# A change to a kernel

A Trainium2 kernel in raw Bass. Each change is traced through the code before it is run; then its result is given, and at the end why.

## The inputs

From the reference program:

~~~python
kernel_name = 'mk_gnn_preln_d2_gnn_r8_b230d1'
~~~

The reference program's inputs, by name, type and shape:

~~~text
x: float32 [6250, 256]
src: int32 [100000]
dst: int32 [100000]
edge_type_64: int32 [100000]
L0_gnn_w_in: float32 [256, 256]
L0_gnn_b_in: float32 [256]
L0_gnn_ln1_g: float32 [2, 256]
L0_gnn_ln1_b: float32 [2, 256]
L0_gnn_ln2_g: float32 [2, 256]
L0_gnn_ln2_b: float32 [2, 256]
L0_gnn_wq: float32 [2, 256, 256]
L0_gnn_bq: float32 [2, 256]
L0_gnn_wk: float32 [2, 256, 256]
L0_gnn_bk: float32 [2, 256]
L0_gnn_wv: float32 [2, 256, 256]
L0_gnn_bv: float32 [2, 256]
L0_gnn_wo: float32 [2, 256, 256]
L0_gnn_bo: float32 [2, 256]
L0_gnn_w1: float32 [2, 256, 1024]
L0_gnn_b1: float32 [2, 1024]
L0_gnn_w2: float32 [2, 1024, 256]
L0_gnn_b2: float32 [2, 256]
L1_gnn_query_emb: float32 [256]
L1_gnn_Wq: float32 [256, 256]
L1_gnn_bq: float32 [256]
L1_gnn_Wk: float32 [256, 256]
L1_gnn_bk: float32 [256]
L1_gnn_Wv: float32 [256, 256]
L1_gnn_bv: float32 [256]
L1_gnn_rel_w: float32 [64, 64]
L1_gnn_Wo: float32 [256, 256]
L1_gnn_bo: float32 [256]
L1_gnn_gamma: float32 [256]
L1_gnn_beta: float32 [256]
~~~

## The kernel

This version passes the check below. Parts that the changes do not touch are left out, as marked.

~~~python
from contextlib import ExitStack, nullcontext
import numpy as np
import concourse.bass as bass
from concourse import mybir
F32 = mybir.dt.float32
I32 = mybir.dt.int32
BF16 = mybir.dt.bfloat16
ALU = mybir.AluOpType
ACT = mybir.ActivationFunctionType
AX_X = mybir.AxisListType.X
P = 128
N = 6250
E = 100000
D = 256
F = 1024
NB = -(-N // P)
NPAD = NB * P
KD = D // P
KF = F // P
EP = -(-E // P)
EPAD = EP * P
CH = 4
CPS = 6
W = CH * CPS
KMAX = NB + E // W
HB = 17
NHB = EP // HB // 2
TYPES = 64
GROUPS = W * TYPES // 512
CLASSES = 64
SKIP = 8191
BIG = 3e38
EPS = 1e-5
# ... lines 34 to 39 stand in the diff
RING = 4
SETTLED = []
DEPTH = 3
SCATTER_LAG = 5
STORE_LAG = 5
def settle(eng):
    eng.sem_inc(SETTLED[0], 1)
class Steps:
    def __init__(self, eng, sem, base=0):
        self.eng, self.sem, self.base, self.n = eng, sem, base, 0
    def __call__(self, ins):
        self.n += 1
        ins.then_inc(self.sem, 1)
        self.eng.wait_ge(self.sem, self.base + self.n)
class Passed:
    def __init__(self, eng, semaphore, by=1):
        self.eng, self.semaphore, self.by = eng, semaphore, by
        self.count = eng.alloc_register()
        eng.reg_mov(self.count, 0)
    def wait(self):
        self.eng.reg_add(self.count, self.count, self.by)
        self.eng.wait_ge(self.semaphore, self.eng.snap(self.count, min_val=1))
def pick(eng, which, do, choices=(0, 1)):
    if isinstance(which, int):
# ... lines 64 to 69 left out
    with eng.If(which < choices[half]):
        pick(eng, which, do, choices[:half])
        eng.nop()
    with eng.Else():
        pick(eng, which, do, choices[half:])
        eng.nop()
def build(nc, x, src, dst, edge_type_64, w, out):
    with ExitStack() as ctx:
# ... lines 78 to 91 left out
        kv_dram = [dram(f"kv_dram{l}", [N, 2 * D]) for l in range(3)]
        rec_dram = [dram("rec_dram0", [NB, P, REC])] + [dram(f"rec_dram{l}", [NB, P, 4 * D]) for l in (1, 2)]
        kv = sb("kv", [P, 2 * W, 2 * D])
        arena = kv[:].rearrange("p a b -> p (a b)")
        used = [0]
        def carve(n, dt=F32, shape=None):
            words = n if dt != BF16 else -(-n // 2)
            view = arena[:, used[0]:used[0] + words].bitcast(dt)[:, 0:n]
            used[0] += words
            assert used[0] <= 2 * W * 2 * D
            return view
        ident = sb("ident", [P, P])
# ... lines 104 to 138 left out
        rec_out = sb("rec_out", [P, OUT_RING, REC])
        scatter_to = sb("scatter_to", [P, RING], I32)
        idx = sb("idx", [P, 2, W], I32)
        meta = sb("meta", [P, META_RING, 2 * W])
# ... lines 143 to 148 left out
        prod = sb("prod", [P, D])
# ... lines 150 to 172 left out
        ps_acc = pb("ps_acc", [P, 512])
# ... lines 174 to 187 left out
        EW = EP + W
# ... lines 189 to 202 left out
        before = carve(CLASSES * NB)
# ... lines 204 to 241 left out
        def bias_load(at, row):
            return bias_rest[:, at:at + D], row.rearrange("(a n) -> a n", a=1).broadcast_to([3, D])
# ... lines 244 to 272 left out
        with nc.Block() as block:
            @block.sync
            def _(sp):
# ... lines 276 to 282 left out
                with sp.Fori(0, NHB) as i:
# ... lines 284 to 309 left out
            def _(act):
                act.wait_ge(t_ld_edges, 32)
                settle(act)
                with act.Fori(0, NHB) as i:
                    for u in range(2):
                        with act.If(i >= 1):
                            act.wait_ge(t_winst[u], 16 * i)
                            settle(act)
                        for n in range(2):
                            at = edge_i[:, bass.ds(n * EW + (i * 2 + u) * HB, 1)]
                            at = bass.AP(tensor=at.tensor, offset=at.offset, ap=[at.ap[0], [1, HB], [1, W]])
                            ins = nc.scalar.copy(window_sb[u][:, :, n * W:(n + 1) * W], at)
                        ins.then_inc(t_win, 1)
            @block.tensor
            def _(pe):
# ... lines 325 to 327 left out
                with pe.Fori(0, NHB) as i:
                    for u in range(2):
                        pe.wait_ge(t_oh, i * 2 + u + 2)
                        for t in range(HB):
                            mm = nc.tensor.matmul(ps_w[:, 0:NB], oh_lo[u][:, t, :], oh_hi[u][:, t, :], start=False,
                                                  stop=False, skip_group_check=True)
                        mm.then_inc(t_hist, 1)
# ... lines 335 to 346 left out
                nc.tensor.transpose(ps_t[0:NB, 0, :], deg_rank, ident[:]).then_inc(t_degT, 1)
            @block.vector
            def _(dve):
# ... lines 350 to 363 left out
                nc.vector.tensor_scalar(ident[:], iota_f[:], part_f[:], None, ALU.is_equal)
# ... lines 365 to 374 left out
                counted = Passed(dve, t_hist)
                with dve.Fori(0, NHB) as i:
                    for u in range(2):
                        with dve.If(i >= 1):
                            counted.wait()
                            settle(dve)
                        at = bass.ds((i * 2 + u) * HB, HB)
                        nc.vector.tensor_tensor(
                            oh_lo[u], iota_b.unsqueeze(1).broadcast_to([P, HB, P]),
                            lo_b[:, at].unsqueeze(2).broadcast_to([P, HB, P]), ALU.is_equal)
                        nc.vector.tensor_tensor(
                            oh_hi[u], iota_b[:, 0:NB].unsqueeze(1).broadcast_to([P, HB, NB]),
                            hi_b[:, at].unsqueeze(2).broadcast_to([P, HB, NB]), ALU.is_equal).then_inc(t_oh, 1)
# ... lines 388 to 440 left out
                ceil_div(b0[:, 2:3], b0[:, 0:1], CH)
                ceil_div(b0[:, 3:4], b0[:, 2:3], CPS)
                step(nc.vector.tensor_scalar(b0[:, 4:5], b0[:, 3:4], -1.0, -float(CPS), ALU.add, ALU.mult))
# ... lines 444 to 457 left out
        class Blocks:
            def __init__(self, eng):
                self.eng = eng
                self.chunks = eng.alloc_register()
                self.rounds = eng.alloc_register()
                eng.reg_mov(self.chunks, 0)
                eng.reg_mov(self.rounds, 0)
            def next(self, b):
                def word(c, lo, hi):
                    sl = slice(2 * b + c, 2 * b + c + 1) if isinstance(b, int) else bass.ds(2 * b + c, 1)
                    return self.eng.value_load(block_row[0:1, sl], min_val=lo, max_val=hi)
                last, earlier = word(0, 1, CPS), word(1, 0, KMAX)
                before = [self.eng.snap(reg, min_val=0, max_val=most)
                          for reg, most in ((self.chunks, KMAX * CPS), (self.rounds, KMAX))]
                self.eng.reg_add(self.chunks, self.chunks, earlier * CPS + last)
                self.eng.reg_add(self.rounds, self.rounds, earlier + 1)
                return last, before[0], earlier, before[1]
        def round_number(k):
            return nc.s_assert_within(k, 0, KMAX - 1, skip_runtime_bounds_check_because="a block has a round per W edges of its fullest node at most")
        def behind(b, lag):
            return nc.s_assert_within(b - lag, 0, NB - 1 - lag, skip_runtime_bounds_check_because="runs only where b is at least the lag")
        def one(parity):
            return slice(parity, parity + 1) if isinstance(parity, int) else bass.ds(parity, 1)
# ... lines 481 to 493 left out
        def transposes(to, of, done):
            for c in range(KD):
                mm = nc.tensor.transpose(to[:, c, :], of[:, c * P:(c + 1) * P], ident[:])
            mm.then_inc(done, 1)
        def bias(to, at):
            nc.tensor.matmul(to, ones_rows[:], bias_parts[:, at:at + to.shape[-1]], start=True, stop=False)
        def project(to, ofT, wt, at, cols=(0, D)):
            a, z = cols
            bias(to, at + a)
            for c in range(KD):
                mm = nc.tensor.matmul(to, ofT[:, c, :], wt[:, c, a:z], start=False, stop=(c == KD - 1))
            return mm
# ... lines 506 to 527 left out
        def exists(b):
            return not isinstance(b, int) or 0 <= b < NB
        with nc.Block() as block:
            @block.sync
            def _(sp):
                blocks = Blocks(sp)
                with sp.Fori(0, NB) as b:
                    _, _, earlier, before_b = blocks.next(b)
                    with sp.Fori(0, earlier + 1) as j:
                        k = round_number(before_b + j)
                        sp.wait_ge(p_slot, k + 1)
                        sp.dma_start(slot_index[bass.ds(k, 1)].rearrange("a p w -> p (a w)"),
                                     flat(idx[:, one(k % 2), :])).then_inc(p_slotst, 16)
                        sp.dma_start(slot_meta[bass.ds(k, 1)].rearrange("a p w -> p (a w)"),
                                     flat(meta[:, one(k % 2), :])).then_inc(p_slotst, 16)
# ... lines 543 to 545 left out
            def _(pool):
                def gather_x(b):
                    def do(u):
                        pool.indirect_dma_start(
                            rec_in[:, u, AT_X:AT_X + D], None, x,
                            bass.IndirectOffsetOnAxis(ap=scatter_to[:, u:u + 1], axis=0),
                            bounds_check=N - 1, oob_is_err=False).then_inc(p_x[u % 2], 16)
# ... lines 553 to 555 left out
                def scatter_kv(b):
                    def do(u):
                        pool.indirect_dma_start(
                            kv_dram[0], bass.IndirectOffsetOnAxis(ap=scatter_to[:, u:u + 1], axis=0),
                            rec_in[:, u, AT_K:AT_K + 2 * D], None, bounds_check=N - 1,
                            oob_is_err=False).then_inc(p_kvst[u % 2], 16)
# ... lines 562 to 564 left out
                def gather_windows(k):
                    def do(u):
                        pool.indirect_dma_start(
                            window[:, u, :], None, windows, bass.IndirectOffsetOnAxis(ap=window_at[:, u:u + 1], axis=0),
                            bounds_check=EPAD - 1, oob_is_err=False).then_inc(p_win, 16)
# ... lines 570 to 572 left out
                def iteration(b):
# ... lines 574 to 578 left out
                    with pool.Fori(0, earlier + 1) as j:
                        gather_windows(before_b + j + 1)
                    pool.nop()
# ... lines 582 to 584 left out
                iteration(0)
                iteration(1)
                with pool.Fori(2, NB - 1) as b:
                    iteration(b)
                iteration(NB - 1)
# ... lines 590 to 594 left out
                pool.wait_ge(p_win, pool.snap(blocks.rounds, min_val=1) * 16 + 16)
                settle(pool)
            @block.vector
            def _(dve):
                def number_nodes(b):
                    if not isinstance(b, int) or b >= RING:
# ... lines 601 to 626 left out
                def slots(b, earlier, before_b):
                    with dve.Fori(0, earlier + 1) as j:
# ... lines 629 to 632 left out
                        with dve.If(j < earlier):
# ... lines 634 to 636 left out
                        with dve.Else():
# ... lines 638 to 640 left out
                        with dve.If(k >= 2):
                            stored.wait()
                            settle(dve)
                        m = flat(meta[:, one(k % 2), :])
# ... lines 645 to 651 left out
                        nc.vector.tensor_scalar(flat(idx[:, one(k % 2), :]), index_f[:], float(SKIP), None,
# ... lines 653 to 655 left out
                    dve.nop()
                def iteration(b):
# ... lines 658 to 670 left out
                    if exists(b):
                        slots(b, earlier, before_b)
                        if not isinstance(b, int) or b < 2 * W:
                            nc.vector.tensor_copy(kv[:, one(b), :].rearrange("p a (z d) -> p (a z) d", d=D),
                                                  zeros_b[:].unsqueeze(1).broadcast_to([P, 2, D]))
                stored = Passed(dve, p_slotst, 32)
# ... lines 677 to 680 left out
                for b in range(RING - 1):
                    iteration(b)
                with dve.Fori(RING - 1, NB - 1) as b:
                    iteration(b)
                iteration(NB - 1)
                iteration(NB)
            @block.scalar
            def _(act):
                def record(b):
# ... lines 690 to 693 left out
                    if not isinstance(b, int) or b:
# ... lines 695 to 697 left out
                def iteration(b):
# ... lines 699 to 722 left out
                iteration(0)
                iteration(1)
                with act.Fori(2, NB) as b:
                    iteration(b)
                iteration(NB)
# ... lines 728 to 730 left out
            def _(pe):
                def iteration(b):
# ... lines 733 to 736 left out
                        pe.wait_ge(p_xnb, b)
                        transposes(ps_t2, xnb, p_tb)
                    if exists(b):
                        pe.wait_ge(p_taT, b + 1)
                        project(ps_w[:, 0:D], xnaT, w_in, B_IN).then_inc(p_h, 1)
                    if exists(b - 1):
                        pe.wait_ge(p_tbT, b)
                        if not isinstance(b, int) or b >= 2:
                            pe.wait_ge(p_rec, b - 1)
                            settle(pe)
                        project_qkv(0, xnbT, p_qkv)
                iteration(0)
                iteration(1)
# ... lines 750 to 760 stand in the diff
            H = HEADS[l]
            DH = D // H
            scale = 1.0 / float(np.sqrt(DH))
            typed = l == 2
            by_rec = 32 if l == 1 else 16
            kept = AT_K if l == 0 else AT_V
            s = dict(between, **{name: sem(f"l{l}_{name}") for name in moved_by_dma})
            if l:
                with nc.Block() as block:
# ... lines 770 to 776 stand in the diff
            chunks = kv[:].rearrange("p (r s) d -> p r s d", s=CH)
            def last_round(counts):
                last, chunks_before, earlier, rounds_before = counts
                return (round_number(rounds_before + earlier), chunks_before + earlier * CPS, last)
            def iterate(eng, iteration, peeled=DEPTH):
                whole = NB - 1 if typed else NB
                for b in range(peeled):
                    iteration(b)
                with eng.Fori(peeled, whole) as b:
                    iteration(b)
                for b in range(whole, NB + DEPTH):
                    iteration(b)
            def last_block(b):
                return isinstance(b, int) and b == NB - 1
            def next_round(k):
                return round_number(k + 1)
            def earlier_rounds(eng, counts, do):
                _, chunks_before, earlier, rounds_before = counts
                with eng.If(earlier > 0):
                    with eng.Fori(0, earlier) as j:
                        do(round_number(rounds_before + j), chunks_before + j * CPS, CPS)
                    eng.nop()
            with nc.Block() as block:
                @block.sync
                def _(sp):
# ... lines 802 to 812 stand in the diff
                            settle(sp)
                        sp.dma_start(flat(idx[:, one(k % 2), :]),
                                     slot_index[bass.ds(k, 1)].rearrange("a p w -> p (a w)")).then_inc(s["idx"], 16)
                        with sp.If(k >= META_RING):
                            scored.wait()
                            settle(sp)
                        with sp.If(k >= 1):
                            sp.wait_ge(s["meta"], 16 * k)
                            settle(sp)
                        sp.dma_start(flat(meta[:, one(k % META_RING), :]),
                                     slot_meta[bass.ds(k, 1)].rearrange("a p w -> p (a w)")).then_inc(s["meta"], 16)
                    def load_record(b):
                        def load(a, z, of):
                            sp.dma_start(flat(rec_in[:, one(b % RING), a:z]), of).then_inc(s["rec"], 16)
                        with sp.If(b >= RING):
                            released.wait()
                            settle(sp)
                        with sp.If(b >= 1):
                            sp.wait_ge(s["rec"], by_rec * b)
# ... lines 832 to 841 left out
                    with sp.Fori(0, NB) as b:
# ... lines 843 to 845 left out
                        with sp.If(earlier > 0):
                            with sp.Fori(0, earlier) as j:
                                load_slots(round_number(rounds_before + j + 1))
                            sp.nop()
                @block.gpsimd
                def _(pool):
                    summed, recorded = Passed(pool, s["summed"]), Passed(pool, s["recq"])
                    scattered, stored = Passed(pool, s["scat"], 16), Passed(pool, s["recst"], 16)
                    def scatter(b):
                        def do(u):
                            if typed:
# ... lines 857 to 859 left out
                            pool.indirect_dma_start(
                                to, bass.IndirectOffsetOnAxis(ap=scatter_to[:, u:u + 1], axis=0), of, None,
                                bounds_check=N - 1, oob_is_err=False).then_inc(s["scat"], 16)
                        recorded.wait()
                        settle(pool)
                        with pool.If(b >= 1) if not isinstance(b, int) else nullcontext():
                            scattered.wait()
                            settle(pool)
                        pick(pool, b % OUT_RING, do, range(OUT_RING))
                        if typed:
                            return
                        with pool.If(b >= 1) if not isinstance(b, int) else nullcontext():
                            stored.wait()
                            settle(pool)
                        pool.dma_start(rec_dram[l + 1][one(b)].rearrange("a p n -> p (a n)"),
# ... lines 875 to 888 stand in the diff
                                gather(c)
                            pool.nop()
                    blocks = Blocks(pool)
                    with pool.Fori(0, NB) as b:
                        counts = blocks.next(b)
# ... lines 894 to 902 stand in the diff
                        with pool.If(b >= SCATTER_LAG):
                            scatter(behind(b, SCATTER_LAG))
                            pool.nop()
                    for b in range(NB - SCATTER_LAG, NB):
                        scatter(b)
                    scattered.wait()
                    settle(pool)
                    if not typed:
                        stored.wait()
                        settle(pool)
                @block.vector
                def _(dve):
                    def chunk_of(k, c, z):
# ... lines 916 to 932 stand in the diff
                                at, at, rel_of(k, c).unsqueeze(2).broadcast_to([P, CH, H, DH]),
                                ALU.add).then_inc(s["relk"], 1)
                        def products(c):
                            if typed:
                                dve.wait_ge(s["relk"], chunk0 + c + 1)
                            at = chunk_of(k, c, 0)
# ... lines 939 to 966 stand in the diff
                    def rel_of(k, c):
                        at = slice(c * CH * TYPES, (c + 1) * CH * TYPES) if isinstance(c, int) else bass.ds(
# ... lines 969 to 974 stand in the diff
                        step(nc.vector.tensor_tensor(smw[:, 0:W * H].rearrange("p (s h) -> p s h", h=H),
                                                     scw.rearrange("p (s h) -> p s h", h=H), cap, ALU.min))
                        step(nc.vector.tensor_reduce(mrun[:, 0:H], smw.rearrange("p (s h) -> p h s", h=H), AX_X,
                                                     ALU.max))
                        view = smw.rearrange("p (s h) -> p s h", h=H)
                        nc.vector.tensor_tensor(view, view, mrun[:, 0:H].unsqueeze(1).broadcast_to([P, W + 1, H]),
                                                ALU.subtract).then_inc(s["to_exp"], 1)
                    def rescale(step, b, k):
                        dve.wait_ge(s["exped"], k + 1)
                        dve.wait_ge(s["acc"], k + b + 1)
                        alpha = exw[:, W * H:]
                        step(nc.vector.tensor_tensor(
                            acc_scaled[:].rearrange("p (h d) -> p h d", h=H), acc[:].rearrange("p (h d) -> p h d", h=H),
                            alpha.unsqueeze(2).broadcast_to([P, H, DH]), ALU.mult))
                        step(nc.vector.tensor_tensor(alpha, alpha, zrun[:, 0:H], ALU.mult))
                        nc.vector.tensor_reduce(zrun[:, 0:H], exw.rearrange("p (s h) -> p h s", h=H), AX_X,
                                                ALU.add).then_inc(s["scaled"], 1)
                    def weigh(k, chunk0, filled):
                        with dve.Fori(0, filled) as c:
                            at = chunk_of(k, c, 1).rearrange("p s (h d) -> p s h d", h=H)
                            wt = exw[:, bass.ds(c * (CH * H), CH * H)].rearrange("p (s h) -> p s h", h=H)
                            nc.vector.tensor_tensor(at, at, wt.unsqueeze(3).broadcast_to([P, CH, H, DH]),
                                                    ALU.mult).then_inc(s["weighted"], 1)
                        dve.nop()
                    def start(b):
                        dve.wait_ge(s["rec"], by_rec * (b + 1))
                        r = rec_in[:, one(b % RING), :]
                        step = Steps(dve, s["start"], b * (1 if typed else 2))
                        if typed:
                            nc.vector.memset(mrun[:], -1e37)
                            step(nc.vector.memset(zrun[:], 0.0))
                        else:
                            nc.vector.memset(zrun[:], 1.0)
                            step(nc.vector.tensor_tensor(prod[:], flat(r[:, :, AT_Q:AT_Q + D]), flat(r[:, :, AT_K:AT_K + D]), ALU.mult))
                            step(nc.vector.tensor_reduce(mrun[:, 0:H], prod[:].rearrange("p (h d) -> p h d", h=H),
                                                         AX_X, ALU.add))
                    def weight_sums(b, k):
                        step = Steps(dve, s["norm"], b * 2)
                        dve.wait_ge(s["scaled"], k + 1)
                        if typed:
# ... lines 1015 to 1019 left out
                    def finish(b, rounds):
# ... lines 1021 to 1024 left out
                        if typed:
                            ins.then_inc(s["mixed"], 1)
                            dve.wait_ge(s["mixed"], b + 1)
                            ins = nc.vector.scalar_tensor_tensor(
                                out=agg[:], in0=flat(rec_in[:, one(b % RING), AT_V:AT_V + D]), scalar=no_edge[:, one(b)],
                                in1=agg[:], op0=ALU.mult, op1=ALU.add)
                        ins.then_inc(s["agg"], 1)
                    def residual(b):
                        step = Steps(dve, s["residual"], b * 2)
                        dve.wait_ge(s["w"], b + 1)
                        step(nc.vector.tensor_tensor(h1[:], flat(rec_in[:, one(b % RING), AT_H:AT_H + D]),
                                                     ps_t2_w[:, D:2 * D],
                                                     ALU.add))
                        stats(step, 0, h1[:], s["var1"])
                    def second(b):
                        step = Steps(dve, s["second"], b * (1 if typed else 2))
# ... lines 1041 to 1050 stand in the diff
                            step(nc.vector.tensor_tensor(xna[:], xna[:], gamma[:], ALU.mult))
                            nc.vector.tensor_tensor(xnb[:], beta[:], x_in, ALU.add).then_inc(s["outx"], 1)
                            dve.wait_ge(s["outx"], b + 1)
                            nc.vector.tensor_tensor(flat(to[:, :, 0:D]), xna[:], xnb[:], ALU.add).then_inc(s["recq"], 1)
                            return
                        dve.wait_ge(s["f2"], b + 1)
                        if l == 0:
                            h = flat(to[:, :, AT_H:AT_H + D])
                            step(nc.vector.tensor_tensor(h, h1[:], ps_w[:, D:2 * D], ALU.add))
                            stats(step, 1, h, s["var2"])
                        else:
                            step(nc.vector.tensor_tensor(h1[:], h1[:], ps_w[:, D:2 * D], ALU.add))
                            x1 = flat(to[:, :, AT_X:AT_X + D])
# ... lines 1064 to 1072 left out
                    def iteration(b):
# ... lines 1074 to 1076 left out
                        if exists(b):
                            counts = blocks.next(b)
                            k, chunk0, filled = last_round(counts)
# ... lines 1080 to 1083 left out
                            def whole(k, chunk0, filled):
                                extra = Steps(dve, s["round"], dve.snap(extras, min_val=0))
                                scores(b, k, chunk0, filled)
                                maxima(extra, k, chunk0, filled)
                                rescale(extra, b, k)
                                weigh(k, chunk0, filled)
                                dve.reg_add(extras, extras, 4)
                            late = exists(b - 1)
                            earlier = counts[2]
                            if late:
                                settle(dve)
                                with dve.If(earlier > 0):
# ... lines 1096 to 1099 left out
                            def finish_late():
                                settle(dve)
                                with dve.If(earlier == 0):
                                    finish_last()
                            scores(b, k, chunk0, filled, finish_late if late else lambda: None)
                            second_part()
                            maxima(last, k, chunk0, filled)
                        else:
                            if exists(b - 1):
                                finish(b - 1, dve.snap(blocks.rounds, min_val=1))
                            second_part()
                        if exists(b - 1):
                            residual(b - 1)
                        if exists(b):
                            rescale(last, b, k)
                        if exists(b - 2) and not typed:
                            scales2(b - 2)
                        if exists(b - 1):
                            scales1(b - 1)
# ... lines 1119 to 1131 stand in the diff
                        act.wait_ge(s["summed"], k + 1)
                        nc.scalar.copy(acc[:], ps_acc[:, 0:D]).then_inc(s["acc"], 1)
                    def turn_sums(b):
                        act.wait_ge(s["aggT"], b + 1)
                        nc.scalar.copy(aggT[:], ps_t).then_inc(s["aggTs"], 1)
                    def exp_round(k):
                        act.wait_ge(s["to_exp"], k + 1)
                        nc.scalar.activation(exw, smw, ACT.Exp, scale=scale).then_inc(s["exped"], 1)
                    def relation_rows(k):
                        act.wait_ge(s["meta"], 16 * (k + 1))
                        settle(act)
                        nc.scalar.copy(types[:], flat(meta[:, one(k % META_RING), W:2 * W])).then_inc(s["types"], 1)
                        act.wait_ge(s["typesT"], k + 1)
                        nc.scalar.copy(typesT, ps_types).then_inc(s["typesTs"], 1)
                        def away(g):
                            act.wait_ge(s["pairs"], k * GROUPS + g + 1)
                            nc.scalar.activation(onehotT[:, g, :], ps_pairs[g], ACT.Abs,
                                                 bias=minus_type[:]).then_inc(s["away"], 1)
# ... lines 1150 to 1163 left out
                    def start(b):
                        act.wait_ge(s["rec"], by_rec * (b + 1))
                        if not isinstance(b, int) or b:
                            act.wait_ge(s["agg"], b)
                            settle(act)
                        if typed:
# ... lines 1170 to 1187 left out
                    def normed2(b):
                        to = rec_out[:, one(b % OUT_RING), :]
# ... lines 1190 to 1208 left out
                    def record(b):
                        to = rec_out[:, one(b % OUT_RING), :]
# ... lines 1211 to 1213 left out
                    def iteration(b):
                        if exists(b - 2) and not typed:
                            feed_forward(b - 2)
                        if exists(b - 3) and not typed:
                            turn_normed(b - 3)
                        if exists(b - 2) and not typed:
                            hidden(b - 2)
                        if exists(b):
                            counts = blocks.next(b)
                            k, chunk0, filled = last_round(counts)
                            start(b)
                        if exists(b - 1):
                            turn_sums(b - 1)
                        if exists(b):
                            def whole(k, chunk0, filled):
                                if typed:
                                    relation_rows(next_round(k))
                                exp_round(k)
                                sum_out(k)
                            earlier_rounds(act, counts, whole)
                            if typed and not last_block(b):
                                relation_rows(next_round(k))
                            exp_round(k)
                        if exists(b - 2) and not typed:
                            act.wait_ge(s["var2"], b - 1)
                            deviation(1, s["sd2"])
                        if exists(b - 1):
                            act.wait_ge(s["var1"], b)
                            deviation(0, s["sd1"])
                        if exists(b - 2) and not typed:
                            normed2(b - 2)
                        if exists(b - 1):
                            normed1(b - 1)
                        if exists(b - 3) and not typed:
                            record(b - 3)
                        if exists(b):
                            sum_out(k)
                    blocks = Blocks(act)
                    if typed:
                        relation_rows(0)
                    iterate(act, iteration)
                @block.tensor
                def _(pe):
                    def sums(k, chunk0, filled):
                        pe.wait_ge(s["scaled"], k + 1)
                        nc.tensor.matmul(ps_acc[:, 0:D], ident[:], acc_scaled[:], start=True, stop=False,
                                         skip_group_check=True)
                        with pe.Fori(0, filled) as c:
# ... lines 1262 to 1269 stand in the diff
                        pe.wait_ge(s["types"], k + 1)
                        nc.tensor.transpose(ps_types, types[:], ident_b[:]).then_inc(s["typesT"], 1)
                        if not isinstance(k, int):
                            pe.wait_ge(s["relrow"], GROUPS * k)
                        pe.wait_ge(s["typesTs"], k + 1)
                        for g in range(GROUPS):
                            for pair in range(4):
                                at = (g * 4 + pair) * P
                                mm = nc.tensor.matmul(ps_pairs[g][:, pair * P:(pair + 1) * P], select[:, at:at + P],
                                                      typesT, start=True, stop=True)
                            mm.then_inc(s["pairs"], 1)
                        for g in range(GROUPS):
                            pe.wait_ge(s["onehot"], k * GROUPS + g + 1)
                            for pair in range(4):
                                for part in range(3):
                                    mm = nc.tensor.matmul(ps_rel[g][:, pair * P:(pair + 1) * P],
                                                          onehotT[:, g, pair * P:(pair + 1) * P], rel_part[:, part, :],
                                                          start=(part == 0), stop=(part == 2))
                            mm.then_inc(s["relp"], 1)
# ... lines 1289 to 1297 left out
                    def feed_forward(b):
                        pe.wait_ge(s["xTs1"], b + 1)
                        if l == 1:
                            pe.wait_ge(s["wload"], 32)
                            settle(pe)
                        for f in range(KF):
                            to = ps_big[:, f // 4, (f % 4) * P:(f % 4 + 1) * P]
                            for c in range(KD):
                                mm = nc.tensor.matmul(to, w_1[:, c, f * P:(f + 1) * P], xnaT[:, c, :],
                                                      start=(c == 0), stop=(c == KD - 1))
                            if f % 4 == 3:
                                mm.then_inc(s["f1"], 1)
                    def feed_out(b):
                        to = ps_w[:, D:2 * D]
                        bias(to, B_2 + l * D)
                        for f in range(KF):
                            pe.wait_ge(s["g"], b * KF + f + 1)
                            mm = nc.tensor.matmul(to, gT[:, f, :], w_2[:, f, :], start=False, stop=(f == KF - 1))
                        mm.then_inc(s["f2"], 1)
# ... lines 1317 to 1319 left out
                    def next_qkv(b):
                        pe.wait_ge(s["xTs2"], b + 1)
                        if not isinstance(b, int) or b:
# ... lines 1323 to 1325 left out
                    def iteration(b):
                        if exists(b - 2) and not typed:
                            turn_hidden(b - 2)
                        if exists(b - 3) and not typed:
                            turn_normed(b - 3)
                        if exists(b - 2) and not typed:
# ... lines 1332 to 1334 left out
                        if exists(b - 2) and not typed:
                            feed_out(b - 2)
                        if exists(b - 3) and not typed:
                            pe.wait_ge(s["xTs2"], b - 2)
                            settle(pe)
                        if exists(b - 1):
                            project_sums(b - 1)
                        if exists(b - 3) and not typed:
                            next_qkv(b - 3)
                        if exists(b):
                            counts = blocks.next(b)
                            k, chunk0, filled = last_round(counts)
                            def whole(k, chunk0, filled):
                                if typed:
                                    relation_rows(next_round(k))
                                sums(k, chunk0, filled)
                            earlier_rounds(pe, counts, whole)
# ... lines 1352 to 1357 stand in the diff
                    iterate(pe, iteration)
        return locals()
_WEIGHTS = [
    "L0_gnn_w_in", "L0_gnn_b_in", "L0_gnn_ln1_g", "L0_gnn_ln1_b", "L0_gnn_ln2_g", "L0_gnn_ln2_b", "L0_gnn_wq",
    "L0_gnn_bq", "L0_gnn_wk", "L0_gnn_bk", "L0_gnn_wv", "L0_gnn_bv", "L0_gnn_wo", "L0_gnn_bo", "L0_gnn_w1",
    "L0_gnn_b1", "L0_gnn_w2", "L0_gnn_b2", "L1_gnn_query_emb", "L1_gnn_Wq", "L1_gnn_bq", "L1_gnn_Wk", "L1_gnn_bk",
    "L1_gnn_Wv", "L1_gnn_bv", "L1_gnn_rel_w", "L1_gnn_Wo", "L1_gnn_bo", "L1_gnn_gamma", "L1_gnn_beta",
]
def kernel(**inputs):
    import concourse.bacc as bacc
    from concourse.bass_utils import run_bass_kernel_spmd
    nc = bacc.Bacc("TRN2", target_bir_lowering=False, num_devices=1)
    arrays, aps = {}, {}
# ... lines 1371 to 1383 left out
    out = nc.dram_tensor("out", (N, D), F32, kind="ExternalOutput").ap()
# ... lines 1385 to 1387 left out
~~~

## The check

Each version is built for the chip and then run in the instruction-level simulator with its race detector on. The run must end, and the outputs must be finite and agree with the reference within bounds. A version can fail by a data race, a semaphore race, a deadlock, NaN or inf, wrong values, a read of memory that it has not written, or a refusal by the build. The simulator fills memory that was never written with NaN and refuses most reads of bytes that still belong to an earlier tile.

## Change 1, to the kernel above

~~~diff
--- before.py
+++ after.py
@@ -34,6 +34,8 @@
 REC = 5 * D
 AT_K, AT_V, AT_Q, AT_H, AT_X = (n * D for n in range(5))
 OUT_RING = 3
+LANDED = 16 * CH
+BESIDE = 2
 META_RING = 4
 assert EP == HB * NHB * 2 and NB == 49
 HEADS = [8, 8, 4]
@@ -750,11 +752,11 @@
                 with pe.Fori(2, NB) as b:
                     iteration(b)
                 iteration(NB)
-        moved_by_dma = ("idx", "meta", "kv0", "kv1", "rec", "recst", "scat", "wload")
+        moved_by_dma = ("idx", "meta", *(f"kv{c}" for c in range(CPS)), "rec", "recst", "scat", "wload")
         between = {name: sem(name) for name in (
             "mul", "score", "relk", "to_exp", "exped", "scaled", "weighted", "summed", "acc", "agg", "round", "start",
             "norm", "residual", "second", "scale1", "scale2", "aggT", "aggTs", "w", "var1", "sd1", "var2", "sd2", "rs1", "xn1", "xT1", "xTs1", "f1", "g", "f2", "rs2", "xn2", "xT2", "xTs2", "qkv", "recq", "types", "typesT", "typesTs", "pairs", "away", "onehot", "relp", "relrow", "outx", "mixed", "last",
-            "arrived")}
+            "used", "taken")}
         numbers = sorted(handle.num for handle in between.values())
         assert numbers[-1] - numbers[0] == len(numbers) - 1
         for l in range(3):
@@ -770,7 +772,7 @@
                     @block.gpsimd
                     def _(pool):
                         pool.sem_clear(range(numbers[0], numbers[-1] + 1))
-            kv_sem = [s["kv0"], s["kv1"]]
+            kv_sem = [s[f"kv{c}"] for c in range(CPS)]
             scw = sc[:, 0:W * H]
             smw = sm[:, 0:(W + 1) * H]
             exw = ex[:, 0:(W + 1) * H]
@@ -802,11 +804,11 @@
                     if l == 1:
                         sp.dma_start(w_1, w["L0_gnn_w1"][1].rearrange("(c p) n -> p c n", p=P)).then_inc(s["wload"], 16)
                         sp.dma_start(w_2, w["L0_gnn_w2"][1].rearrange("(c p) n -> p c n", p=P)).then_inc(s["wload"], 16)
-                    arrived, scored = Passed(sp, s["arrived"]), Passed(sp, s["scaled"])
+                    looked_up, scored = Passed(sp, s["to_exp"]), Passed(sp, s["scaled"])
                     released = Passed(sp, s["outx" if l else "var1"])
                     def load_slots(k):
                         with sp.If(k >= 2):
-                            arrived.wait()
+                            looked_up.wait()
                             settle(sp)
                         with sp.If(k >= 1):
                             sp.wait_ge(s["idx"], 16 * k)
@@ -875,14 +877,17 @@
                                        flat(rec_out[:, one(b % OUT_RING), kept:kept + 4 * D])).then_inc(s["recst"], 16)
                     def gather_round(u, k, filled):
                         def gather(c):
+                            pool.wait_ge(s["used"], k * CPS + c + 1)
+                            settle(pool)
+                            pool.wait_ge(s["taken"], k * CPS + c + 1)
+                            settle(pool)
                             for slot in range(c * CH, (c + 1) * CH):
                                 pool.indirect_dma_start(
                                     kv[:, u * W + slot, :], None, kv_dram[l],
                                     bass.IndirectOffsetOnAxis(ap=idx[:, u, slot:slot + 1], axis=0),
-                                    bounds_check=N - 1, oob_is_err=False).then_inc(kv_sem[u], 16)
-                        gather(0)
-                        for c in range(1, CPS):
-                            if isinstance(filled, int):
+                                    bounds_check=N - 1, oob_is_err=False).then_inc(kv_sem[c], 16)
+                        for c in range(CPS):
+                            if c == 0 or isinstance(filled, int):
                                 gather(c)
                                 continue
                             with pool.If(filled > c):
@@ -894,9 +899,6 @@
                         def gathers(k, _, filled):
                             pool.wait_ge(s["idx"], 16 * (k + 1))
                             settle(pool)
-                            with pool.If(k >= 2):
-                                summed.wait()
-                                settle(pool)
                             pick(pool, k % 2, lambda u: gather_round(u, k, filled))
                         earlier_rounds(pool, counts, gathers)
                         gathers(*last_round(counts))
@@ -916,17 +918,12 @@
                         return chunks[:, one((k % 2) * CPS + c), :, z * D:(z + 1) * D].rearrange("p a s d -> p (a s) d")
                     def scores(b, k, chunk0, filled, meanwhile=lambda: None):
                         q = flat(rec_in[:, one(b % RING), AT_Q:AT_Q + D]).unsqueeze(1).broadcast_to([P, CH, D])
-                        for u in range(2):
-                            dve.reg_add(sent[u], sent[u], ((k + 1 + u) % 2) * (filled * (16 * CH)))
-                        for u in range(2):
-                            dve.wait_ge(kv_sem[u], dve.snap(sent[u], min_val=0))
-                            settle(dve)
-                        nc.vector.memset(prod[:, 0:1], 0.0).then_inc(s["arrived"], 1)
                         if typed:
                             dve.wait_ge(s["relrow"], GROUPS * (k + 1))
                             settle(dve)
-                        else:
-                            dve.wait_ge(s["meta"], 16 * (k + 1))
+                        def landed(c):
+                            landings[c].wait()
+                            dve.sem_inc(s["taken"], 1)
                         def add_relation(c):
                             at = chunk_of(k, c, 0).rearrange("p s (h d) -> p s h d", h=H)
                             nc.vector.tensor_tensor(
@@ -939,28 +936,36 @@
                             nc.vector.tensor_tensor(at, at, q, ALU.mult).then_inc(s["mul"], 1)
                         def head_sums(c):
                             dve.wait_ge(s["mul"], chunk0 + c + 1)
-                            if typed:
-                                settle(dve)
+                            settle(dve)
                             nc.vector.tensor_reduce(
                                 scw[:, slice(c * CH * H, (c + 1) * CH * H) if isinstance(c, int) else
                                     bass.ds(c * (CH * H), CH * H)].rearrange("p (s h) -> p s h", h=H),
                                 chunk_of(k, c, 0).rearrange("p s (h d) -> p s h d", h=H), AX_X,
                                 ALU.add).then_inc(s["score"], 1)
-                        if typed:
-                            add_relation(0)
-                        else:
-                            products(0)
-                        meanwhile()
-                        settle(dve)
-                        with dve.If(filled > 1) if not isinstance(filled, int) else nullcontext():
-                            with dve.Fori(1, filled) as c:
-                                if typed:
+                        def next_chunk(c):
+                            landed(c)
+                            if typed:
+                                if c:
                                     products(c - 1)
-                                    add_relation(c)
-                                else:
-                                    products(c)
+                                add_relation(c)
+                            else:
+                                products(c)
+                            if c:
                                 head_sums(c - 1)
-                            dve.nop()
+                        next_chunk(0)
+                        for c in range(1, CPS):
+                            if isinstance(filled, int):
+                                next_chunk(c)
+                            else:
+                                with dve.If(filled > c):
+                                    next_chunk(c)
+                                    dve.nop()
+                                with dve.Else():
+                                    dve.sem_inc(s["taken"], 1)
+                                    dve.nop()
+                            if c == BESIDE:
+                                meanwhile()
+                                settle(dve)
                         if typed:
                             products(filled - 1)
                         head_sums(filled - 1)
@@ -969,6 +974,8 @@
                             c * (CH * TYPES), CH * TYPES)
                         return rel_rows[:, one(k % 2), at].rearrange("p a (s d) -> p (a s) d", d=TYPES)
                     def maxima(step, k, chunk0, filled):
+                        dve.wait_ge(s["meta"], 16 * (k + 1))
+                        settle(dve)
                         dve.wait_ge(s["score"], chunk0 + filled)
                         cap = flat(meta[:, one(k % META_RING), 0:W]).unsqueeze(2).broadcast_to([P, W, H])
                         nc.vector.tensor_copy(smw[:, W * H:], mrun[:, 0:H])
@@ -1041,10 +1048,13 @@
                         x_in = flat(rec_in[:, one(b % RING), AT_X:AT_X + D])
                         to = rec_out[:, one(b % OUT_RING), :]
                         if not isinstance(b, int) or b >= OUT_RING:
-                            scattered.wait()
-                            if not typed:
-                                stored.wait()
-                            settle(dve)
+                            with nullcontext() if isinstance(b, int) else dve.If(b >= OUT_RING):
+                                scattered.wait()
+                                settle(dve)
+                                if not typed:
+                                    stored.wait()
+                                    settle(dve)
+                                dve.nop()
                         nc.vector.tensor_copy(scatter_to[:, one(b % OUT_RING)], flat(node_rank[:, one(b), 0:1]))
                         if typed:
                             dve.wait_ge(s["xn1"], b + 1)
@@ -1119,13 +1129,13 @@
                         if exists(b):
                             weigh(k, chunk0, filled)
                             weight_sums(b, k)
-                    sent = [dve.alloc_register(f"l{l}_sent{u}") for u in range(2)]
                     extras = dve.alloc_register(f"l{l}_extras")
-                    for reg in (*sent, extras):
-                        dve.reg_mov(reg, 0)
+                    dve.reg_mov(extras, 0)
+                    landings = [Passed(dve, kv_sem[c], LANDED) for c in range(CPS)]
+                    dve.sem_inc(s["taken"], CPS)
                     scattered, stored = Passed(dve, s["scat"], 16), Passed(dve, s["recst"], 16)
                     blocks = Blocks(dve)
-                    iterate(dve, iteration, 2 + OUT_RING)
+                    iterate(dve, iteration)
                 @block.scalar
                 def _(act):
                     def sum_out(k):
@@ -1262,8 +1272,14 @@
                             pe.wait_ge(s["weighted"], chunk0 + c + 1)
                             at = chunks[:, one((k % 2) * CPS + c), :, D:2 * D]
                             for slot in range(CH):
-                                nc.tensor.matmul(ps_acc[:, 0:D], ident[:], at[:, :, slot, :].rearrange(
+                                mm = nc.tensor.matmul(ps_acc[:, 0:D], ident[:], at[:, :, slot, :].rearrange(
                                     "p a d -> p (a d)"), start=False, stop=False, skip_group_check=True)
+                            mm.then_inc(s["used"], 1)
+                        if not isinstance(filled, int):
+                            with pe.If(filled < CPS):
+                                with pe.Fori(filled, CPS):
+                                    pe.sem_inc(s["used"], 1)
+                                pe.nop()
                         nc.tensor.matmul(ps_acc[:, 0:32], ident_b[:], zeros_b[:, 0:32], start=False, stop=True,
                                          skip_group_check=True).then_inc(s["summed"], 1)
                     def relation_rows(k):
@@ -1352,6 +1368,7 @@
                             if typed and not last_block(b):
                                 relation_rows(next_round(k))
                             sums(k, chunk0, filled)
+                    pe.sem_inc(s["used"], 2 * CPS)
                     blocks = Blocks(pe)
                     if typed:
                         relation_rows(0)
~~~

### Trace

1. The hunks in order.
- Constants LANDED = 64 and BESIDE = 2.
- Per-layer DMA semaphores kv0, kv1 become kv0..kv5. "arrived" is replaced by "used" and "taken" in `between`.
- `kv_sem` is indexed by chunk, not by parity.
- SP's idx reuse waits on `to_exp` instead of `arrived`.
- Pool: every chunk gather waits on `used` and `taken`. The per-round `summed` wait goes.
- DVE `scores`: waits per chunk, python-unrolled, with `meanwhile` after chunk 2. The `meta` wait moves to `maxima`.
- DVE `second`: a runtime guard on the ring waits, and peeling goes from 5 to 3.
- DVE set-up: six `Passed` registers and `taken` += 6.
- PE: `used` += 1 per chunk, padding for short rounds, and 12 up front.

2. `used` thresholds. Pool waits `k * CPS + c + 1`. PE starts at 12 and adds 6 per round.
- Round 0, c=5 needs 6 and round 1, c=5 needs 12, so both are free.
- Round 2, c=0 needs 13, the first chunk of round 0. Round 2, c=5 needs 18.
- Round k, c therefore means chunk c of round k-2, the last owner of `(k % 2) * CPS + c`.
- A round with filled = 2 gives 2 matmul increments and `pe.Fori(filled, CPS)` gives 4, six in all. A full last round skips the If. Earlier rounds pass the int CPS and give six. The totals close.

3. `taken` thresholds. DVE starts at 6 and adds one per chunk, landed or skipped.
- Round 1, c=0 needs 7, which is DVE's wait on round 0, chunk 0.
- The increments follow chunk order on one engine. The Else arm also gives one. In an int round every `next_chunk` gives one.
- One use of kv{c} is therefore in flight at a time. `landings[c]` adds 64 for exactly the four 16-step gathers of `range(c * CH, (c + 1) * CH)`. When filled <= c, neither gather nor landing happens.
- The warning about two transfers sharing a semaphore is met, because only the full 64 is waited for and the next four cannot be issued before it.

4. Does a gather overwrite data still read by DVE? Round k+2 chunk c follows `used` of round k chunk c, whose matmuls wait on `weighted`. `weigh(k)` comes after the score reads, which `maxima` waits for with `chunk0 + filled`. Both halves of kv are covered.

5. Does the padding weaken step 2? The lines are `mm.then_inc(s["used"], 1)` and then `pe.sem_inc(s["used"], 1)`.
- The Trainium skill (PSUM page) says a sequencer-only increment waits only for dispatch of earlier work, not for its completion.
- Take filled = 1 in round 0: `used` is 12, the matmuls of chunk 0 are queued, and the pads could bring 17 before the matmul increment. Pool's wait for 13 (round 2, c=0) could then pass early.
- The other guards do not close this alone. `taken` >= 13 needs round 1 chunk 0 landed at DVE, which does not need the round 0 sums. idx for round 2 needs only `to_exp` of round 0.
- The exposure is narrow. PE has already passed `weighted` for the last chunk, so only the matmuls still in the queue are outstanding. Pool must then issue a gather with about 1 us to its first byte.
- On strict chip reasoning this is a weak order. Whether `sem_inc` here is modelled as retiring behind the engine's earlier matmuls is not shown in the printed lines. It stays open as the chief risk.

6. SP's idx reuse. `looked_up` for k=2 waits `to_exp` >= 1. That instruction follows every landing of round 0, so the offsets in `idx[:, 0]` have been consumed. Round k's load waits for round k-2, which matches the two slots.

7. Does the later release deadlock?
- idx k needs `to_exp(k-2)`. DVE reaches it after scores(k-2) and `second_part`.
- `second_part` in iteration b may wait on scatter(b-5), which Pool issues after the gathers of block b.
- Those gathers need `taken` of round k-1 and `used` of round k-2, both behind DVE's position.
- Typed `relation_rows(k+1)` on Act and PE needs meta k+1, hence `to_exp(k-1)`, already given before DVE's scores(k). There is no cycle.

8. Moving `meanwhile` behind chunk 2. `finish(b - 1)` now follows the landing of chunk 2 of round k. Pool's gather there needs PE's sums(k-2), which precede PE's `project_sums(b - 1)`. The landings do not depend on finish(b-1). With filled = 1 the c == 2 call still runs, since it sits outside the If.

9. The score loop for filled = 3, untyped: products 0; products 1, head_sums 0; products 2, head_sums 1; then `head_sums(filled - 1)` does 2. Typed: add 0; products 0, add 1, sums 0; products 1, add 2, sums 1; then products 2 and sums 2. The counters are chunk0+1..chunk0+3 in order, and each is waited for.

10. The `meta` wait in `maxima`. It stands before `cap` is read. SP waits for 16k before issuing load k, so 16(k+1) is met by load k alone. `relation_rows` on Act has its own wait. META_RING reuse still goes by `scaled`.

11. The guard in `second`. In the Fori from b=3 the untyped argument is b-2 = 1, 2, 3. The If skips 1 and 2 and waits at 3, for scatter 0 and store 0. The register in `Passed` moves only inside the arm. Peeled tail blocks wait unconditionally and are well above 3. Act and PE already use peeling 3. DVE's hidden helper lines may have other conditions, and those are left out.

12. New names. "used" and "taken" lie in `between`, so the clear before layers 1 and 2 covers them and the start increments are repeated after it. kv{c} is new per layer. The total semaphore count is partly hidden, though the rise is 13. The removed `prod` memset fed only `arrived`. `summed` on Pool is merely unused.

13. Operands. Int c in `chunk_of` and `rel_of` is handled. `Fori` with a runtime start is a form absent from the printed code before, apart from int starts, and the skill does not say whether it is refused. It is guarded by `filled < CPS`.

14. Weighing. The counts, ring distances, landing semaphores and wait graph agree. The one real doubt is the padding of step 5, where PE's sequencer and its matmuls raise the same semaphore. If the checker separates them, a semaphore race on `used` would come first. The riskiest new access is the chunk gather into kv, closed by `pool.wait_ge(s["used"], k * CPS + c + 1)` if the pads retire in program order. The forecast leans narrowly to a pass.

Verdict before the run: it passes the check (chance of passing: 56 in 100).

### Result

The version failed with a semaphore race.

~~~text
SemaphoreRace: Pool (I-3115) waits for semaphore $202 used >= 19, which can be met by PE (I-6430) (incremented it to 19) and also by PE (I-6439) (incremented it to 21): on hardware the wait may pass after either.
~~~

## Trying a fix

Step 5 found it: Pool's `used >= 19` counts round 1, chunk 0 (12 + 6 + 1). I-6430's 19 fits that matmul; I-6439's 21 fits a pad after two filled chunks. PE must wait for its filled-chunk increments before padding.

~~~diff
--- before.py
+++ after.py
@@ -1278,4 +1278,6 @@
                         if not isinstance(filled, int):
                             with pe.If(filled < CPS):
+                                pe.wait_ge(s["used"], k * CPS + filled + 2 * CPS)
+                                settle(pe)
                                 with pe.Fori(filled, CPS):
                                     pe.sem_inc(s["used"], 1)
~~~

Before round k's pads `used` stands at 12 + 6k, and its matmuls raise it by `filled`. The new wait counts exactly those, so every pad comes after them, and a pad cannot stand in for a queued matmul. No other engine is needed for the wait to end. The risks are PE register use for the longer expression and a second race in `taken` or the landings that this one hid. A pass is likely. Chance of passing: 77 in 100.

The patched version passed the check.

The run confirms that the added wait removes the reported race and shows no second fault; the patched version was not run on a chip. The patch cures the fault: each pad now follows the completion of its round's filled-chunk matmuls. It gives up an overlap in short last rounds, where PE's sequencer stalls for those matmuls before it queues the closing matmul and PE's later work. The pads could also stand behind that closing matmul and a wait on `summed`.

## Why change 1 failed

By the Trainium skill (PSUM page), an increment attached to a matmul fires at its completion, while one that runs on the sequencer waits only for earlier work to be dispatched. Before the change, Pool waited on `summed`, attached to the round's closing matmul, and matmuls complete in order.

A chip is exposed too: the gather could overwrite values that `ps_acc` still sums. The `taken` wait does not always close this: where the next block has a single round, DVE takes the landings of chunks 0 to 2 before `finish(b - 1)` waits for the sums. The window is narrow, and no chip run shows harm.

The trace in hindsight. Step 5 reached the fault and stated the rule, then left it open because "Whether `sem_inc` here is modelled as retiring behind the engine's earlier matmuls is not shown". For the chip the PSUM page already answers that: a sequencer-only increment with no wait or drain in front of it is not a completion signal. Its example, 12 plus five pads giving 17 against a wait for 13, was a complete counterexample, and neither `taken` nor `idx` closed it. Citing the roughly 1 us to a DMA's first byte only narrowed the window; latency orders nothing.

Step 14 then forecast a pass "if the pads retire in program order", an assumption that contradicts the rule step 5 had quoted. Step 4's "Both halves of kv are covered" fails for the V half, since it takes `used` to mean finished matmuls. Step 2's "The totals close" holds for the final sums only; the intermediate values can be reached by the wrong increments, so its "Round k, c therefore means chunk c of round k-2" is false.

The counts of `taken`, the landings and the 13 added semaphores recount correctly, and the patched version leaves them as they were.

To carry over. When a change pads a completion count with bare `sem_inc` on an engine whose instructions raise the same semaphore at completion, check whether a pad can help to meet a wait before the completions that the wait is meant to count. A pad is safe where it is ordered after those completions, or after the wait itself; where neither holds, put a wait on the completion increments in front of it.
